# Loading of the hot-table ids at kernel start: one small DMA to four partitions, then a VectorE spread across each quadrant

A Trainium2 kernel in raw Bass, reviewed for correctness before it was run.

## The reference

~~~python
import numpy as np
import jax
import jax.numpy as jnp
def _softmax(x, axis=-1):
    return jax.nn.softmax(x, axis=axis)
def _gelu(x):
    return jax.nn.gelu(x, approximate=True)
def _silu(x):
    return jax.nn.silu(x)
def _sigmoid(x):
    return jax.nn.sigmoid(x)
def _layernorm(x, axis=-1, eps=1e-05):
    m = jnp.mean(x, axis=axis, keepdims=True)
    v = jnp.var(x, axis=axis, keepdims=True)
    return (x - m) / jnp.sqrt(v + eps)
def _scatter_add(tgt, idx, src, axis=0):
    return tgt.at[idx].add(src)
def _segment_sum(src, seg, n):
    return jax.ops.segment_sum(src, seg, n)
kernel_name = 'mk_dlrm_tower_d1_rec_r8_325c94'
def setup_inputs(seed: int=0):
    np.random.seed(seed)
    _w = jnp.asarray
    def _rec_inputs():
        import jax
        import jax.numpy as jnp
        _tk = jax.random.key(seed)
        dense_ctx = jax.random.normal(jax.random.fold_in(_tk, 190), (2048, 16), jnp.float32)
        ids = jnp.stack([jax.random.randint(jax.random.fold_in(_tk, 200 + f), (2048,), 0, v, jnp.int32) for f, v in enumerate([12500, 1250, 1250, 125000, 1250, 12500, 125000, 1000, 1000, 125000, 12500, 1250, 12500, 1250, 1000, 1250, 1250, 1250, 1250, 1250, 1000, 1000, 1250, 1000, 1250, 12500, 12500, 1250, 1250, 12500, 1250, 1000, 1000, 1000, 1000, 1250, 1250, 1000, 1000, 1250])], axis=1)
        tbl_0 = 0.05 * jax.random.normal(jax.random.fold_in(_tk, 500 + 0), (12500, 64), jnp.float32)
        tbl_1 = 0.05 * jax.random.normal(jax.random.fold_in(_tk, 500 + 1), (1250, 64), jnp.float32)
        tbl_2 = 0.05 * jax.random.normal(jax.random.fold_in(_tk, 500 + 2), (1250, 64), jnp.float32)
        tbl_3 = 0.05 * jax.random.normal(jax.random.fold_in(_tk, 500 + 3), (125000, 64), jnp.float32)
        tbl_4 = 0.05 * jax.random.normal(jax.random.fold_in(_tk, 500 + 4), (1250, 64), jnp.float32)
        tbl_5 = 0.05 * jax.random.normal(jax.random.fold_in(_tk, 500 + 5), (12500, 64), jnp.float32)
        tbl_6 = 0.05 * jax.random.normal(jax.random.fold_in(_tk, 500 + 6), (125000, 64), jnp.float32)
        tbl_7 = 0.05 * jax.random.normal(jax.random.fold_in(_tk, 500 + 7), (1000, 64), jnp.float32)
        tbl_8 = 0.05 * jax.random.normal(jax.random.fold_in(_tk, 500 + 8), (1000, 64), jnp.float32)
        tbl_9 = 0.05 * jax.random.normal(jax.random.fold_in(_tk, 500 + 9), (125000, 64), jnp.float32)
        tbl_10 = 0.05 * jax.random.normal(jax.random.fold_in(_tk, 500 + 10), (12500, 64), jnp.float32)
        tbl_11 = 0.05 * jax.random.normal(jax.random.fold_in(_tk, 500 + 11), (1250, 64), jnp.float32)
        tbl_12 = 0.05 * jax.random.normal(jax.random.fold_in(_tk, 500 + 12), (12500, 64), jnp.float32)
        tbl_13 = 0.05 * jax.random.normal(jax.random.fold_in(_tk, 500 + 13), (1250, 64), jnp.float32)
        tbl_14 = 0.05 * jax.random.normal(jax.random.fold_in(_tk, 500 + 14), (1000, 64), jnp.float32)
        tbl_15 = 0.05 * jax.random.normal(jax.random.fold_in(_tk, 500 + 15), (1250, 64), jnp.float32)
        tbl_16 = 0.05 * jax.random.normal(jax.random.fold_in(_tk, 500 + 16), (1250, 64), jnp.float32)
        tbl_17 = 0.05 * jax.random.normal(jax.random.fold_in(_tk, 500 + 17), (1250, 64), jnp.float32)
        tbl_18 = 0.05 * jax.random.normal(jax.random.fold_in(_tk, 500 + 18), (1250, 64), jnp.float32)
        tbl_19 = 0.05 * jax.random.normal(jax.random.fold_in(_tk, 500 + 19), (1250, 64), jnp.float32)
        tbl_20 = 0.05 * jax.random.normal(jax.random.fold_in(_tk, 500 + 20), (1000, 64), jnp.float32)
        tbl_21 = 0.05 * jax.random.normal(jax.random.fold_in(_tk, 500 + 21), (1000, 64), jnp.float32)
        tbl_22 = 0.05 * jax.random.normal(jax.random.fold_in(_tk, 500 + 22), (1250, 64), jnp.float32)
        tbl_23 = 0.05 * jax.random.normal(jax.random.fold_in(_tk, 500 + 23), (1000, 64), jnp.float32)
        tbl_24 = 0.05 * jax.random.normal(jax.random.fold_in(_tk, 500 + 24), (1250, 64), jnp.float32)
        tbl_25 = 0.05 * jax.random.normal(jax.random.fold_in(_tk, 500 + 25), (12500, 64), jnp.float32)
        tbl_26 = 0.05 * jax.random.normal(jax.random.fold_in(_tk, 500 + 26), (12500, 64), jnp.float32)
        tbl_27 = 0.05 * jax.random.normal(jax.random.fold_in(_tk, 500 + 27), (1250, 64), jnp.float32)
        tbl_28 = 0.05 * jax.random.normal(jax.random.fold_in(_tk, 500 + 28), (1250, 64), jnp.float32)
        tbl_29 = 0.05 * jax.random.normal(jax.random.fold_in(_tk, 500 + 29), (12500, 64), jnp.float32)
        tbl_30 = 0.05 * jax.random.normal(jax.random.fold_in(_tk, 500 + 30), (1250, 64), jnp.float32)
        tbl_31 = 0.05 * jax.random.normal(jax.random.fold_in(_tk, 500 + 31), (1000, 64), jnp.float32)
        tbl_32 = 0.05 * jax.random.normal(jax.random.fold_in(_tk, 500 + 32), (1000, 64), jnp.float32)
        tbl_33 = 0.05 * jax.random.normal(jax.random.fold_in(_tk, 500 + 33), (1000, 64), jnp.float32)
        tbl_34 = 0.05 * jax.random.normal(jax.random.fold_in(_tk, 500 + 34), (1000, 64), jnp.float32)
        tbl_35 = 0.05 * jax.random.normal(jax.random.fold_in(_tk, 500 + 35), (1250, 64), jnp.float32)
        tbl_36 = 0.05 * jax.random.normal(jax.random.fold_in(_tk, 500 + 36), (1250, 64), jnp.float32)
        tbl_37 = 0.05 * jax.random.normal(jax.random.fold_in(_tk, 500 + 37), (1000, 64), jnp.float32)
        tbl_38 = 0.05 * jax.random.normal(jax.random.fold_in(_tk, 500 + 38), (1000, 64), jnp.float32)
        tbl_39 = 0.05 * jax.random.normal(jax.random.fold_in(_tk, 500 + 39), (1250, 64), jnp.float32)
        _rk = jax.random.fold_in(_tk, 7)
        W_top1 = 0.0354441 * jax.random.normal(jax.random.fold_in(_tk, 801), (796, 512), jnp.float32)
        W_top2 = 0.0441942 * jax.random.normal(jax.random.fold_in(_tk, 802), (512, 256), jnp.float32)
        W_top3 = 0.0625 * jax.random.normal(jax.random.fold_in(_tk, 803), (256, 1), jnp.float32)
        b_top1 = jnp.zeros((512,), jnp.float32)
        b_top2 = jnp.zeros((256,), jnp.float32)
        return (dense_ctx, ids, tbl_0, tbl_1, tbl_2, tbl_3, tbl_4, tbl_5, tbl_6, tbl_7, tbl_8, tbl_9, tbl_10, tbl_11, tbl_12, tbl_13, tbl_14, tbl_15, tbl_16, tbl_17, tbl_18, tbl_19, tbl_20, tbl_21, tbl_22, tbl_23, tbl_24, tbl_25, tbl_26, tbl_27, tbl_28, tbl_29, tbl_30, tbl_31, tbl_32, tbl_33, tbl_34, tbl_35, tbl_36, tbl_37, tbl_38, tbl_39, W_top1, b_top1, W_top2, b_top2, W_top3)
    dense_ctx, ids, tbl_0, tbl_1, tbl_2, tbl_3, tbl_4, tbl_5, tbl_6, tbl_7, tbl_8, tbl_9, tbl_10, tbl_11, tbl_12, tbl_13, tbl_14, tbl_15, tbl_16, tbl_17, tbl_18, tbl_19, tbl_20, tbl_21, tbl_22, tbl_23, tbl_24, tbl_25, tbl_26, tbl_27, tbl_28, tbl_29, tbl_30, tbl_31, tbl_32, tbl_33, tbl_34, tbl_35, tbl_36, tbl_37, tbl_38, tbl_39, W_top1, b_top1, W_top2, b_top2, W_top3 = _rec_inputs()
    def _L0_rec_setup():
        import jax, jax.numpy as jnp
        import numpy as np
        def _pair_indices(num_fields):
            i_idx, j_idx = np.triu_indices(num_fields, k=1)
            return (jnp.asarray(i_idx), jnp.asarray(j_idx))
        key = jax.random.key(seed)
        k1, k2 = jax.random.split(key)
        B, F, D = (256, 40, 64)
        P = F * (F - 1) // 2
        x = jax.random.normal(k1, (B, F, D), dtype=jnp.float32)
        W = jax.random.normal(k2, (P, D, D), dtype=jnp.float32) * (1.0 / np.sqrt(D))
        return {'x': x, 'W': W}
    _L0_rec_all = _L0_rec_setup()
    _L0_rec_in = {k: v for k, v in _L0_rec_all.items() if k in ('W',)}
    del _L0_rec_all
    return {'dense_ctx': dense_ctx, 'ids': ids, 'tbl_0': tbl_0, 'tbl_1': tbl_1, 'tbl_2': tbl_2, 'tbl_3': tbl_3, 'tbl_4': tbl_4, 'tbl_5': tbl_5, 'tbl_6': tbl_6, 'tbl_7': tbl_7, 'tbl_8': tbl_8, 'tbl_9': tbl_9, 'tbl_10': tbl_10, 'tbl_11': tbl_11, 'tbl_12': tbl_12, 'tbl_13': tbl_13, 'tbl_14': tbl_14, 'tbl_15': tbl_15, 'tbl_16': tbl_16, 'tbl_17': tbl_17, 'tbl_18': tbl_18, 'tbl_19': tbl_19, 'tbl_20': tbl_20, 'tbl_21': tbl_21, 'tbl_22': tbl_22, 'tbl_23': tbl_23, 'tbl_24': tbl_24, 'tbl_25': tbl_25, 'tbl_26': tbl_26, 'tbl_27': tbl_27, 'tbl_28': tbl_28, 'tbl_29': tbl_29, 'tbl_30': tbl_30, 'tbl_31': tbl_31, 'tbl_32': tbl_32, 'tbl_33': tbl_33, 'tbl_34': tbl_34, 'tbl_35': tbl_35, 'tbl_36': tbl_36, 'tbl_37': tbl_37, 'tbl_38': tbl_38, 'tbl_39': tbl_39, 'W_top1': W_top1, 'b_top1': b_top1, 'W_top2': W_top2, 'b_top2': b_top2, 'W_top3': W_top3, 'L0_rec_W': _L0_rec_in['W']}
def reference(dense_ctx, ids, tbl_0, tbl_1, tbl_2, tbl_3, tbl_4, tbl_5, tbl_6, tbl_7, tbl_8, tbl_9, tbl_10, tbl_11, tbl_12, tbl_13, tbl_14, tbl_15, tbl_16, tbl_17, tbl_18, tbl_19, tbl_20, tbl_21, tbl_22, tbl_23, tbl_24, tbl_25, tbl_26, tbl_27, tbl_28, tbl_29, tbl_30, tbl_31, tbl_32, tbl_33, tbl_34, tbl_35, tbl_36, tbl_37, tbl_38, tbl_39, W_top1, b_top1, W_top2, b_top2, W_top3, L0_rec_W):
    import jax
    import jax.numpy as jnp
    def _L0_rec_ref(x, W):
        import jax, jax.numpy as jnp
        import numpy as np
        def _pair_indices(num_fields):
            i_idx, j_idx = np.triu_indices(num_fields, k=1)
            return (jnp.asarray(i_idx), jnp.asarray(j_idx))
        B, F, D = x.shape
        i_idx, j_idx = _pair_indices(F)
        vi = x[:, i_idx, :]
        vj = x[:, j_idx, :]
        viW = jnp.einsum('bpd,pde->bpe', vi, W)
        out = jnp.einsum('bpe,bpe->bp', viW, vj)
        return out
    e = jnp.stack([tbl_0[ids[:, 0]], tbl_1[ids[:, 1]], tbl_2[ids[:, 2]], tbl_3[ids[:, 3]], tbl_4[ids[:, 4]], tbl_5[ids[:, 5]], tbl_6[ids[:, 6]], tbl_7[ids[:, 7]], tbl_8[ids[:, 8]], tbl_9[ids[:, 9]], tbl_10[ids[:, 10]], tbl_11[ids[:, 11]], tbl_12[ids[:, 12]], tbl_13[ids[:, 13]], tbl_14[ids[:, 14]], tbl_15[ids[:, 15]], tbl_16[ids[:, 16]], tbl_17[ids[:, 17]], tbl_18[ids[:, 18]], tbl_19[ids[:, 19]], tbl_20[ids[:, 20]], tbl_21[ids[:, 21]], tbl_22[ids[:, 22]], tbl_23[ids[:, 23]], tbl_24[ids[:, 24]], tbl_25[ids[:, 25]], tbl_26[ids[:, 26]], tbl_27[ids[:, 27]], tbl_28[ids[:, 28]], tbl_29[ids[:, 29]], tbl_30[ids[:, 30]], tbl_31[ids[:, 31]], tbl_32[ids[:, 32]], tbl_33[ids[:, 33]], tbl_34[ids[:, 34]], tbl_35[ids[:, 35]], tbl_36[ids[:, 36]], tbl_37[ids[:, 37]], tbl_38[ids[:, 38]], tbl_39[ids[:, 39]]], axis=1)
    z = _L0_rec_ref(e, L0_rec_W)
    z = z.reshape(z.shape[0], -1)
    h = jnp.concatenate([z, dense_ctx], axis=1)
    h = jnp.maximum(h @ W_top1 + b_top1, 0.0)
    h = jnp.maximum(h @ W_top2 + b_top2, 0.0)
    y = h @ W_top3
    return y
_drawn_inputs = setup_inputs
def setup_inputs(seed=0):
    import zlib
    import numpy as np
    out = dict(_drawn_inputs(seed))
    spreads = {'b_top1': (0.0, 0.1), 'b_top2': (0.0, 0.1)}
    factors = {}
    for name, (base, spread) in spreads.items():
        noise = np.random.default_rng([zlib.crc32(name.encode()), seed]).standard_normal(out[name].shape)
        drawn = base * np.exp(spread * noise) if base else spread * noise
        out[name] = jnp.asarray(drawn.astype(out[name].dtype))
    for name, factor in factors.items():
        out[name] = (out[name] * factor).astype(out[name].dtype)
    return out
~~~

## The kernel before

This version passed the check below.

~~~python
import concourse.bass as bass
import concourse.mybir as mybir
import numpy as np
from contextlib import ExitStack
B, F, D, DENSE = 2048, 40, 64, 16
N1, N2 = 512, 256
P128 = 128
SIZES = (512, 512, 512, 512)
GROUPS = len(SIZES)
GB = max(SIZES)
FIRST_ROW = [sum(SIZES[:_g]) for _g in range(GROUPS)]
TILES = [_s // P128 for _s in SIZES]
PAIRS = F // 2
JP = 4
J0 = PAIRS - JP
B_ROWS = 16
B_PAIRS = 2 * B_ROWS * 2 * JP
ORDER = list(range(F))
for _a, _b in ((31, 35), (23, 36), (21, 39)):
    ORDER[_a], ORDER[_b] = _b, _a
HOT_ROWS, HOT_TILES = 125, 8
HOT_IDS, HOT_TABLES = J0, J0 + 2 * JP
def row_items(k):
    last = J0 if k < B_ROWS else PAIRS
    out = [("b", k)] if k < B_ROWS else []
    out += [("a", k, jp) for jp in range(last - 1, k, -1)]
    return out + ([("d", k)] if k % 4 == 0 else [])
A_US, DVE_US, ACT_US, HOT_US = 1.33, 1.15, 3.83, 42.0
RAMP_TO, A_LAST = 10, 8
def ramp_units(a_items, b_items):
    here = {k: max(HOT_US, 14.0 + 10.4 * (J0 - k)) for k in range(PAIRS)}
    out, a, i, now, act = [], 0, 0, HOT_US, HOT_US
    while a_items[a][1] >= RAMP_TO:
        a_here, b_here = here[a_items[a][1]], here[b_items[i][1]]
        if b_here <= now and act <= now + DVE_US:
            out.append((b_items[i], True))
            i, act, now = i + 1, max(act, now + DVE_US) + ACT_US, now + DVE_US
        elif a_here <= now:
            out.append((a_items[a], False))
            a, now = a + 1, now + A_US
        elif b_here <= now:
            out.append((b_items[i], False))
            i, now = i + 1, now + 2 * DVE_US
        else:
            now = min(a_here, b_here)
    a0, i0 = a, i
    apart = (len(a_items) - A_LAST - a0) / (len(b_items) - i0)
    while a < len(a_items) or i < len(b_items):
        if i < len(b_items) and a >= a0 + apart * (i - i0) and b_items[i][1] >= a_items[a][1]:
            out.append((b_items[i], i % 6 != 5))
            i += 1
        else:
            out.append((a_items[a], False))
            a += 1
    return out
def group_units(g):
    a_items = [item for k in reversed(range(PAIRS)) for item in row_items(k) if item[0] != "b"]
    b_items = [("b", k, t) for k in reversed(range(B_ROWS)) for t in range(TILES[g])]
    if g == 0:
        return [item for item, _ in ramp_units(a_items, b_items)]
    out, i = [], 0
    for a, item in enumerate(a_items):
        out.append(item)
        while i < len(b_items) and a >= 3 + 1.86 * i:
            out.append(b_items[i])
            i += 1
    return out
GROUP_UNITS = [group_units(_g) for _g in range(GROUPS)]
U0 = [sum(len(_u) for _u in GROUP_UNITS[:_g]) for _g in range(GROUPS + 1)]
UNITS = [(_g, _u) for _g in range(GROUPS) for _u in GROUP_UNITS[_g]]
TOTAL = len(UNITS)
A_AT = [_n for _n in range(TOTAL) if UNITS[_n][1][0] != "b"]
B_AT = [_n for _n in range(TOTAL) if UNITS[_n][1][0] == "b"]
A_INDEX = {_n: _a for _a, _n in enumerate(A_AT)}
B_INDEX = {_n: _b for _b, _n in enumerate(B_AT)}
A_ITEMS = [_u for _u in GROUP_UNITS[0] if _u[0] != "b"]
A_COUNT = len(A_ITEMS)
QUADS = (A_COUNT + 1) // 2
D_AT = [_n for _n in range(TOTAL) if UNITS[_n][1][0] == "d"]
PART = 32
PART_ENDS = (QUADS - 2 * PART, QUADS - PART, QUADS)
ZT = 2 * len(PART_ENDS) + 1
ZB_TILE = ZT - 2
H2 = ZB_TILE - 2
DENSE_ROW = 16
RAMP_SUMS = [_act for _u, _act in ramp_units(A_ITEMS, [_u for _u in GROUP_UNITS[0] if _u[0] == "b"]) if _u[0] == "b"]
B0 = [sum(B_ROWS * _t for _t in TILES[:_g]) for _g in range(GROUPS + 1)]
def z_part(q):
    part = sum(q >= end for end in PART_ENDS)
    return part, q - (PART_ENDS[part - 1] if part else 0)
def z_place(block, half):
    part, at = z_part(block // 4)
    if part == 0:
        return 32 * (block % 4) + at + PART_ENDS[0] * half, 0
    return 32 * (block % 4) + at, 2 * part - 1 + half
def quad_units(q):
    g, x = divmod(q, QUADS)
    return [A_AT[g * A_COUNT + a] for a in range(2 * x, min(2 * x + 2, A_COUNT))]
def quads_before(a):
    if a < P_SLOTS:
        return 0
    g, x = divmod(a - P_SLOTS, A_COUNT)
    return g * QUADS + x // 2 + 1
def strip_ends(x, strip):
    if x == QUADS - 2 and A_COUNT % 2:
        return strip > 1
    return x + 1 in PART_ENDS
def unit_pairs(item):
    k = item[1]
    if item[0] == "d":
        return [(0, 1, 2 * k, 2 * k + 1, False, 0), (0, 0, 2 * k + 2, 2 * k + 3, True, 1),
                (1, 0, 2 * k + 4, 2 * k + 5, False, 0), (1, 1, 2 * k + 6, 2 * k + 7, True, 1)]
    return [(b, h, 2 * k + b, 2 * item[2] + h, False, b) for b in range(2) for h in range(2)]
def on_act(i):
    if i < len(RAMP_SUMS):
        return RAMP_SUMS[i]
    return i % 6 != 5
def on_pool(i):
    return i >= len(RAMP_SUMS) and not on_act(i)
def act_sums(i):
    return sum(on_act(x) for x in range(i))
def pool_sums(i):
    return sum(on_pool(x) for x in range(i))
def dve_sums(i):
    return i - act_sums(i) - pool_sums(i)
def v_slot(g, k):
    return 2 * J0 + k - J0 if k >= J0 else g % 2 * J0 + k
U_SLOTS, P_SLOTS, PB_SLOTS, STAGE_SLOTS = 3, 8, 3, 4
HOT_SLOTS = P_SLOTS
LAG = 3
MLP_STEPS = N1 // P128 + N2 // P128 + 1
W_COLS, WB_COLS = 2 * D, 2 * JP * D
CHUNK, W_SLOTS = 10 * W_COLS, 3
def w_layout(g):
    at, place = 0, {}
    for unit in GROUP_UNITS[g]:
        item = unit[:2] if unit[0] == "b" else unit
        if item in place:
            continue
        cols = WB_COLS if item[0] == "b" else W_COLS
        if at % CHUNK + cols > CHUNK:
            at += CHUNK - at % CHUNK
        place[item] = at
        at += cols
    return place, -(-at // CHUNK)
W_PLACES = [w_layout(_g) for _g in range(min(GROUPS, 2))]
W_LOADS = [W_PLACES[min(_g, 1)][1] for _g in range(GROUPS)]
CHUNKS = [(_g, _x) for _g in range(GROUPS) for _x in range(W_LOADS[_g])]
W_SETS = [0, W_LOADS[0], W_LOADS[0] + W_LOADS[1]]
def w_of(n):
    g, unit = UNITS[n]
    at = W_PLACES[min(g, 1)][0][unit[:2] if unit[0] == "b" else unit]
    return sum(W_LOADS[:g]) + at // CHUNK, at % CHUNK
W_LAST = {}
for _n in range(TOTAL):
    W_LAST[w_of(_n)[0]] = _n
J_LAST = [max(_n for _n in range(TOTAL) if UNITS[_n][0] == _g and UNITS[_n][1][1] >= J0) for _g in range(GROUPS)]
def gathers(m):
    return 0 if m < JP else 2 * TILES[m // PAIRS]
def stage_index(m):
    g, r = divmod(m, PAIRS)
    return g * (PAIRS - JP) + r - JP
def ring_count(m):
    g, r = divmod(m, PAIRS)
    if r < JP:
        return sum(gathers(x * PAIRS + r) for x in range(g + 1))
    return sum(gathers(x) for x in range(m + 1)
               if x % PAIRS >= JP and (stage_index(m) - stage_index(x)) % STAGE_SLOTS == 0)
RUN_END, TIES_US, RAMP_UNITS = JP + 4, 40.0, 60
HOT_STEPS = [("tr", 0, 0)] + [s for _r in range(1, JP) for s in (("tr", 0, _r), ("back", 0, _r - 1))] + [("back", 0, JP - 1)]
MLP_APART = 10
def red_at(q):
    late = 1.9 if q % QUADS == PART_ENDS[0] else 0
    return min(quad_units(q)[-1] + LAG + 0.1 + late, TOTAL - 0.4 + 0.0001 * q)
def ztr_at(g):
    return B_AT[B0[g + 1] - 1] + 7.2
def mlp_at(g, m):
    at = red_at((g + 1) * QUADS - 1)
    return at + 0.01 * (m + 1) if g == GROUPS - 1 else int(at) + 8.6 + MLP_APART * m
def pair_needed(step):
    return step[1] * PAIRS + PAIRS - 1 - UNITS[step[2]][1][1]
def mix_at(n):
    g, (_, k) = UNITS[n]
    free = quads_before(A_INDEX[n])
    return max(n - 4, TR_UNIT[g * PAIRS + PAIRS - 1 - k] + 0.31, red_at(free - 1) + 0.01 if free else 0)
def tr_before(m):
    before = stage_index(m) - STAGE_SLOTS
    if m % PAIRS < JP or before < 0:
        return 0
    return before // (PAIRS - JP) * PAIRS + before % (PAIRS - JP) + JP + 1
def stage_free(m, transposed):
    return transposed >= tr_before(m) and (m % PAIRS or m < 2 * PAIRS or transposed >= 0)
SUM_US = 3.0
STEP_US = {"main": 0.885, "red": 0.885, "tr": 0.65, "ztr": 1.0}
GATHER_US, PAUSE_US, REST_US, LAND_US = 1.25, 0.2, 0.6, 6.0
SPACE_US = (1.5, 1.6, 1.7, 1.8)
def step_us(step):
    if step[0] == "mlp":
        return 6.15 if step[2] < 4 else 3.6 if step[2] < 6 else 0.7
    return STEP_US[step[0]]
def schedule():
    steps = [(n, ("main", UNITS[n][0], n)) for n in range(TOTAL)]
    steps += [(red_at(q), ("red", *divmod(q, QUADS))) for q in range(GROUPS * QUADS)]
    steps += [(ztr_at(g), ("ztr", g, 0)) for g in range(GROUPS)]
    steps += [(mlp_at(g, m), ("mlp", g, m)) for g in range(GROUPS) for m in range(MLP_STEPS)]
    steps = [s for _, s in sorted(steps, key=lambda x: x[0])]
    landed, end = {}, 5.0
    for m in range(RUN_END):
        end += gathers(m) * (GATHER_US + PAUSE_US)
        landed[m] = end + 2.2
    owed, sums = [], []
    out, marks, count, now, due, pair = list(HOT_STEPS), [], {"main": 0, "red": 0, "mlp": 0, "ztr": 0}, HOT_US, TIES_US, JP
    issued, pool = RUN_END, end
    for at, step in enumerate(steps):
        if step[0] == "main":
            need = pair_needed(step)
            while pair <= need:
                while pair not in landed:
                    marks.append(None)
                    due = max(due, now) + GATHER_US + REST_US
                    pool = max(pool + GATHER_US, due)
                    if len(marks) == sum(gathers(m) for m in range(RUN_END, issued + 1)):
                        landed[issued] = pool + LAND_US
                        issued += 1
                now = max(now, landed[pair]) + STEP_US["tr"] + (1.3 if pair == need else 0)
                out.append(("tr", *divmod(pair, PAIRS)))
                pair += 1
        if pair < issued and landed[pair] <= now and (pair < 2 * PAIRS or count["main"] >= U0[pair // PAIRS - 1] + 4):
            out.append(("tr", *divmod(pair, PAIRS)))
            now += STEP_US["tr"]
            pair += 1
        out.append(step)
        now += step_us(step)
        count[step[0]] += 1
        if step[0] == "main" and UNITS[step[2]][1][0] == "b" and on_pool(B_INDEX[step[2]]):
            owed.append((now + 2.0, B_INDEX[step[2]]))
        while owed and owed[0][0] <= now:
            sums.append((owed.pop(0)[1], len(marks)))
            pool = max(pool, now) + SUM_US
        room = int(step_us(steps[at + 1]) / 1.9) if at + 1 < len(steps) else 0
        room = max(room, 1 + int((now - due) / SPACE_US[0]) if count["main"] < RAMP_UNITS else 0)
        if due > now + (0.9 if room > 1 else 0):
            continue
        for extra in range(max(room, 1)):
            if issued == GROUPS * PAIRS or step[0] == "ztr" or not stage_free(issued, pair):
                break
            marks.append(None if extra else (step[0], count[step[0]]))
            if count["main"] < RAMP_UNITS:
                pool, due = max(pool + GATHER_US + PAUSE_US, now), due + SPACE_US[0]
            else:
                pool = max(pool + GATHER_US, now + 1.9 * extra)
                if extra + 1 >= room:
                    due = max(now + 1.9 * extra - 1.0, due) + SPACE_US[issued // PAIRS]
            if len(marks) == sum(gathers(m) for m in range(RUN_END, issued + 1)):
                landed[issued] = pool + LAND_US
                issued += 1
    sums += [(i, len(marks)) for _, i in owed]
    return out, marks, sums
PE_STEPS, GATHER_MARKS, POOL_SUMS = schedule()
TR_UNIT, _units = [], 0
for _s in PE_STEPS:
    if _s[0] == "main":
        _units += 1
    elif _s[0] == "tr":
        TR_UNIT.append(_units - 0.5 + 0.0001 * len(TR_UNIT))
U_USES = [s for s in PE_STEPS if s[0] != "red"]
U_AT = {s: k for k, s in enumerate(U_USES)}
def act_order():
    steps = [(TR_UNIT[m] + 0.3, ("v", *divmod(m, PAIRS))) for m in range(GROUPS * PAIRS)]
    steps += [(TR_UNIT[min(r + 1, JP - 1)] + 0.30005 + 0.00001 * r, ("vn", 0, r)) for r in range(JP)]
    steps += [(red_at(g * QUADS + end - 1) + 0.00001, ("z", g, p)) for g in range(GROUPS)
              for p, end in enumerate(PART_ENDS) if p]
    steps += [(red_at(g * QUADS + PART_ENDS[0] - 1) + 0.00001, ("z0", g, 0)) for g in range(GROUPS)]
    steps += [(B_AT[i] + 1.5 + 0.2 * j, ("sum", i, j)) for i in range(len(B_AT)) if on_act(i) for j in range(4 * JP)]
    steps += [(ztr_at(g) + 0.00001, ("zb", g, 0)) for g in range(GROUPS)]
    steps += [(mix_at(n), ("mix", UNITS[n][0], n)) for n in D_AT]
    steps += [(mlp_at(g, m) + 0.00001, ("mlp", g, m)) for g in range(GROUPS) for m in range(MLP_STEPS)]
    return [s for _, s in sorted(steps, key=lambda x: x[0])]
ACT_STEPS = act_order()
Z_STEPS = [s for s in ACT_STEPS if s[0] in ("z", "zb")]
Z_COUNT = {s: n + 1 for n, s in enumerate(Z_STEPS)}
Z0_BEFORE = {quad_units(_g * QUADS + PART_ENDS[0] - 1)[-1] + LAG + 1: _g for _g in range(GROUPS)}
def z0_tile(g):
    return ZT if g % 2 else 0
def z_tiles(step):
    return (ZB_TILE, ZB_TILE + 1) if step[0] == "zb" else (2 * step[2] - 1, 2 * step[2])
def build(nc, ids, ids_hot, tables, dense_t, w_units, w1, b1, w2, b2, w3, y):
    fp32, i32 = mybir.dt.float32, mybir.dt.int32
    ALU = mybir.AluOpType
    ACT = mybir.ActivationFunctionType
    AX = mybir.AxisListType
    ctx = ExitStack()
    with ctx:
        def sb(name, shape, dt=fp32):
            return ctx.enter_context(nc.sbuf_tensor(name, shape, dt))
        def sem(name):
            return ctx.enter_context(nc.semaphore(name))
        V = sb("V", [P128, 2 * J0 + JP, GB])
        VN = sb("VN", [P128, 2, GB // P128, WB_COLS])
        wf = sb("wf", [P128, W_SLOTS, CHUNK])
        P = sb("P", [P128, P_SLOTS, 2, GB])
        PB = sb("PB", [P128, PB_SLOTS, 2, WB_COLS])
        zB = sb("zB", [P128, GB // P128, B_PAIRS])
        z = sb("z", [P128, ZT + 1, GB])
        w1s = sb("w1s", [P128, ZT, N1])
        w2s = sb("w2s", [P128, N1 // P128, N2])
        w3s = sb("w3s", [P128, N2 // P128])
        b1s = sb("b1s", [P128, N1 // P128])
        b2s = sb("b2s", [P128, N2 // P128])
        h1 = sb("h1", [P128, N1 // P128, GB])
        stage = sb("stage", [P128, STAGE_SLOTS, GB // P128, P128])
        idx = sb("idx", [P128, B // P128, F], i32)
        ident = sb("ident", [P128, P128])
        sel = sb("sel", [P128, 63])
        ranks = sb("ranks", [P128, HOT_TILES])
        rest = sb("rest", [P128, 512])
        Ups = ctx.enter_context(nc.psum_tensor("Ups", [P128, U_SLOTS, 2, 512], fp32))
        Zps = ctx.enter_context(nc.psum_tensor("Zps", [P128, 2, 512], fp32))
        idx_loaded = sem("idx_loaded")
        rested = sem("rested")
        consts_loaded = sem("consts_loaded")
        ranks_made = sem("ranks_made")
        hot_loaded = [sem(f"hot_loaded{n}") for n in range(JP)]
        hot_made = sem("hot_made")
        hot_read = sem("hot_read")
        back_done = sem("back_done")
        vn_done = sem("vn_done")
        ident_zeroed = sem("ident_zeroed")
        ident_ready = sem("ident_ready")
        sel_zeroed = sem("sel_zeroed")
        sel_ready = sem("sel_ready")
        gathered = [sem(f"gathered{n}") for n in range(STAGE_SLOTS)]
        natural = [sem(f"natural{n}") for n in range(JP)]
        wf_loaded = [sem(f"wf_loaded{n}") for n in range(W_SLOTS)]
        dense_loaded = sem("dense_loaded")
        tr_done = sem("tr_done")
        main_done = sem("main_done")
        red_done = sem("red_done")
        ztr_done = sem("ztr_done")
        mlp_done = sem("mlp_done")
        mul_done = sem("mul_done")
        sums_act = sem("sums_act")
        sums_dve = sem("sums_dve")
        sums_pool = sem("sums_pool")
        halved = sem("halved")
        z0_copied = sem("z0_copied")
        z0_done = sem("z0_done")
        v_done = sem("v_done")
        mixed = sem("mixed")
        z_done = sem("z_done")
        mlp_out = sem("mlp_out")
        y_written = sem("y_written")
        block = ctx.enter_context(nc.Block())
        def wait(eng, s, value):
            if value > 0:
                eng.wait_ge(s, value)
        def natural_rows(m, t):
            g, r = divmod(m, PAIRS)
            if r < JP:
                at = P128 * (JP - 1 - r)
                return VN[:, g % 2, t, at:at + P128]
            return stage[:, stage_index(m) % STAGE_SLOTS, t, :]
        def landed(m):
            r = m % PAIRS
            return natural[r] if r < JP else gathered[stage_index(m) % STAGE_SLOTS]
        def hot(n):
            return P[:HOT_ROWS, n % HOT_SLOTS, :, :]
        @block.sync
        def _(sp):
            sp.dma_start(idx[:, :, :], ids).then_inc(idx_loaded, 16)
            for r in range(JP):
                j = 2 * (JP - 1 - r)
                sp.dma_start(V[:HOT_ROWS, HOT_IDS + j:HOT_IDS + j + 2, :].bitcast(i32),
                             ids_hot[j:j + 2, :].partition_broadcast(HOT_ROWS)).then_inc(hot_loaded[r], 16)
                for f in range(2):
                    sp.dma_start(V[:HOT_ROWS, HOT_TABLES + j + f, :],
                                 tables[ORDER[2 * J0 + j + f]].rearrange("(p k) e -> p (k e)", k=HOT_TILES)
                                 ).then_inc(hot_loaded[r], 16)
            for c, (group, load) in enumerate(CHUNKS):
                if c == W_SLOTS:
                    for dst, src in (
                        (w1s[:, :, :], w1),
                        (w2s[:, :, :], w2.rearrange("(k p) n -> p k n", p=P128)),
                        (w3s[:, :], w3),
                        (b1s[:, :], b1),
                        (b2s[:, :], b2),
                    ):
                        sp.dma_start(dst, src).then_inc(consts_loaded, 16)
                if c >= W_SLOTS:
                    sp.wait_ge(main_done, W_LAST[c - W_SLOTS] + 1)
                for g in range(GROUPS):
                    if c == w_of(J_LAST[g])[0] + 4:
                        sp.wait_ge(z0_done, g + 1)
                        sp.dma_start(z[DENSE_ROW:DENSE_ROW + DENSE, z0_tile(g), :SIZES[g]],
                                     dense_t[:, FIRST_ROW[g]:FIRST_ROW[g] + SIZES[g]]).then_inc(dense_loaded, 16)
                x = W_SETS[min(group, 1)] + load
                sp.dma_start(wf[:, c % W_SLOTS, :], w_units[:, x * CHUNK:(x + 1) * CHUNK]
                             ).then_inc(wf_loaded[c % W_SLOTS], 16)
            sp.wait_ge(y_written, 16 * GROUPS)
        @block.gpsimd
        def _(pool):
            pool.memset(ident[:, :], 0.0).then_inc(ident_zeroed, 1)
            pool.wait_ge(ident_zeroed, 1)
            pool.affine_select(out=ident[:, :], in_=ident[:, :], compare_op=ALU.not_equal, fill=1.0, base=0,
                               pattern=[[-1, P128]], channel_multiplier=1).then_inc(ident_ready, 1)
            pool.iota(ranks[:, :], pattern=[[1, HOT_TILES]], base=0, channel_multiplier=HOT_TILES,
                      allow_small_or_imprecise_dtypes=True).then_inc(ranks_made, 1)
            pool.wait_ge(idx_loaded, 16)
            pool.wait_ge(ident_ready, 1)
            marks, rests, issued, summed = iter(GATHER_MARKS), 0, 0, 0
            def row_sums(i):
                n = B_AT[i]
                g, (_, k, t) = UNITS[n]
                at = 4 * JP * (B_ROWS - 1 - k)
                pool.wait_ge(mul_done, n + 1)
                wait(pool, ztr_done, g)
                p = PB[:, i % PB_SLOTS, :, :].rearrange("p b (j e) -> p (b j) e", e=D)
                adds = 5 * pool_sums(i)
                for s in range(6):
                    e = D >> s + 1
                    if s:
                        pool.wait_ge(halved, adds + s)
                    if s < 5:
                        pool.tensor_tensor(p[:, :, :e], p[:, :, :e], p[:, :, e:2 * e], ALU.add).then_inc(halved, 1)
                pool.tensor_tensor(zB[:, t, at:at + 4 * JP], p[:, :, 0], p[:, :, 1], ALU.add).then_inc(sums_pool, 1)
            for m in range(JP, GROUPS * PAIRS):
                g, r = divmod(m, PAIRS)
                if r == 0 and g > 1:
                    pool.wait_ge(mul_done, U0[g - 1])
                wait(pool, tr_done, tr_before(m))
                for t in range(TILES[g]):
                    for f in range(2):
                        while m >= RUN_END and summed < len(POOL_SUMS) and POOL_SUMS[summed][1] <= issued:
                            row_sums(POOL_SUMS[summed][0])
                            summed += 1
                        issued += m >= RUN_END
                        mark = next(marks) if m >= RUN_END else None
                        if mark:
                            kind, count = mark
                            pool.wait_ge({"main": main_done, "red": red_done, "mlp": mlp_done}[kind], count)
                        elif (m, t, f) > (JP, 0, 0):
                            rests += 1
                            pool.memset(rest[:, :] if m >= PAIRS else rest[:, :P128], 0.0).then_inc(rested, 1)
                            pool.wait_ge(rested, rests)
                        field = ORDER[2 * (PAIRS - 1 - r) + f]
                        pool.indirect_dma_start(
                            out=natural_rows(m, t)[:, D * f:D * f + D], out_offset=None, in_=tables[field][:, :],
                            in_offset=bass.IndirectOffsetOnAxis(
                                ap=idx[:, FIRST_ROW[g] // P128 + t, field:field + 1], axis=0),
                        ).then_inc(landed(m), 16)
            for i, _ in POOL_SUMS[summed:]:
                row_sums(i)
        @block.scalar
        def _(act):
            for step in ACT_STEPS:
                kind, g, x = step
                if kind == "sum":
                    n = B_AT[g]
                    (group, (_, k, t)), (b, j) = UNITS[n], divmod(x, 2 * JP)
                    at = 4 * JP * (B_ROWS - 1 - k) + x
                    if x == 0:
                        act.wait_ge(mul_done, n + 1)
                        wait(act, ztr_done, group)
                    p = PB[:, g % PB_SLOTS, b, D * j:D * j + D]
                    last = act.activation(p, p, ACT.Copy, accum_out=zB[:, t, at:at + 1])
                    if x == 4 * JP - 1:
                        last.then_inc(sums_act, 1)
                    continue
                rows = SIZES[g]
                if kind == "v":
                    slot = U_AT[("tr", g, x)] % U_SLOTS
                    act.wait_ge(tr_done, g * PAIRS + x + 1)
                    if x < JP and g:
                        act.wait_ge(mul_done, J_LAST[g - 1] + 1)
                    if x >= JP and g > 1:
                        act.wait_ge(mul_done, U0[g - 1])
                    act.copy(V[:, v_slot(g, PAIRS - 1 - x), :rows], Ups[:, slot, 0, :rows]).then_inc(v_done, 1)
                elif kind == "vn":
                    slot = U_AT[("back", 0, x)] % U_SLOTS
                    at = P128 * (JP - 1 - x)
                    act.wait_ge(back_done, x + 1)
                    act.copy(VN[:, 0, :, at:at + P128],
                             Ups[:, slot, 0, :].rearrange("p (t e) -> p t e", e=P128)).then_inc(vn_done, 1)
                elif kind == "mix":
                    k, a = UNITS[x][1][1], A_INDEX[x]
                    act.wait_ge(v_done, g * PAIRS + PAIRS - k)
                    wait(act, red_done, quads_before(a))
                    lo, hi = slice(0, D), slice(D, 2 * D)
                    for to, b, source, at in ((hi, 0, hi, k), (lo, 0, lo, k + 1), (lo, 1, hi, k + 2), (hi, 1, lo, k + 3)):
                        last = act.copy(P[to, a % P_SLOTS, b, :rows], V[source, v_slot(g, at), :rows])
                    last.then_inc(mixed, 1)
                elif kind == "z0":
                    act.wait_ge(red_done, g * QUADS + PART_ENDS[0])
                    if g > 1:
                        act.wait_ge(mlp_done, (g - 2) * MLP_STEPS + 4)
                    act.copy(z[:, z0_tile(g), :rows], Zps[:, 0, :rows]).then_inc(z0_copied, 1)
                elif kind == "z":
                    act.wait_ge(red_done, g * QUADS + PART_ENDS[x])
                    if g:
                        act.wait_ge(mlp_done, (g - 1) * MLP_STEPS + 4)
                    if g and 2 * x - 1 == H2:
                        act.wait_ge(y_written, 16 * g)
                    act.copy(z[:, 2 * x - 1:2 * x + 1, :rows], Zps[:, :, :rows]).then_inc(z_done, 1)
                elif kind == "zb":
                    slot = U_AT[("ztr", g, 0)] % U_SLOTS
                    act.wait_ge(ztr_done, g + 1)
                    if g:
                        act.wait_ge(mlp_done, (g - 1) * MLP_STEPS + 4)
                    act.copy(z[:, ZB_TILE:ZB_TILE + 2, :rows], Ups[:, slot, :, :rows]).then_inc(z_done, 1)
                else:
                    slot = U_AT[("mlp", g, x)] % U_SLOTS
                    out = Ups[:, slot, 0, :rows]
                    if g == 0 and x == 0:
                        act.wait_ge(consts_loaded, 16 * 5)
                    act.wait_ge(mlp_done, g * MLP_STEPS + x + 1)
                    if x < 4:
                        act.activation(h1[:, x, :rows], out, ACT.Relu, bias=b1s[:, x:x + 1]).then_inc(mlp_out, 1)
                    elif x < 6:
                        act.activation(z[:, H2 + x - 4, :rows], out, ACT.Relu, bias=b2s[:, x - 4:x - 3]
                                       ).then_inc(mlp_out, 1)
                    else:
                        act.copy(z[:, H2, :P128], out[:, :P128]).then_inc(mlp_out, 1)
                        act.wait_ge(mlp_out, (g + 1) * MLP_STEPS)
                        act.dma_start(y[FIRST_ROW[g]:FIRST_ROW[g] + rows, :].rearrange("(t n) o -> t (n o)", n=P128),
                                      z[0:P128:32, H2, :P128]).then_inc(y_written, 16)
        @block.vector
        def _(dve):
            dve.memset(sel[:, :], 0.0).then_inc(sel_zeroed, 1)
            dve.wait_ge(sel_zeroed, 1)
            dve.memset(sel[:, 31:32], 1.0).then_inc(sel_ready, 1)
            dve.wait_ge(ranks_made, 1)
            for r in range(JP):
                j = HOT_IDS + 2 * (JP - 1 - r)
                dve.wait_ge(hot_loaded[r], 16 * 3)
                for x in range(HOT_TILES):
                    n = HOT_TILES * r + x
                    before, last = divmod(n - HOT_SLOTS, HOT_TILES)
                    if n >= HOT_SLOTS and last == HOT_TILES - 1:
                        dve.wait_ge(tr_done, before + 1)
                    elif n >= HOT_SLOTS:
                        dve.wait_ge(hot_read, (HOT_TILES - 1) * before + last + 1)
                    dve.tensor_scalar(hot(n), V[:HOT_ROWS, j:j + 2, :].bitcast(i32), ranks[:HOT_ROWS, x:x + 1], None,
                                      ALU.is_equal).then_inc(hot_made, 1)
            def row_sums(n):
                g, (_, k, t) = UNITS[n]
                i = B_INDEX[n]
                at = 4 * JP * (B_ROWS - 1 - k)
                dve.wait_ge(mul_done, n + 1)
                wait(dve, ztr_done, g)
                dve.tensor_reduce(zB[:, t, at:at + 4 * JP],
                                  PB[:, i % PB_SLOTS, :, :].rearrange("p b (j e) -> p (b j) e", e=D), AX.X, ALU.add
                                  ).then_inc(sums_dve, 1)
            owed = None
            for n in range(TOTAL):
                g, unit = UNITS[n]
                rows, slot, k = SIZES[g], U_AT[("main", g, n)] % U_SLOTS, unit[1]
                dve.wait_ge(main_done, n + 1)
                if unit[0] == "b":
                    i = B_INDEX[n] - PB_SLOTS
                    if i >= 0 and on_act(i):
                        dve.wait_ge(sums_act, act_sums(i + 1))
                    elif i >= 0 and on_pool(i):
                        dve.wait_ge(sums_pool, pool_sums(i + 1))
                    elif i >= 0:
                        dve.wait_ge(sums_dve, dve_sums(i + 1))
                    if B_INDEX[n] == 0:
                        dve.wait_ge(vn_done, JP)
                    v = VN[:, g % 2, unit[2]:unit[2] + 1, :].to_broadcast([P128, 2, WB_COLS])
                    dve.tensor_tensor(PB[:, B_INDEX[n] % PB_SLOTS, :, :], Ups[:, slot, :, :], v, ALU.mult
                                      ).then_inc(mul_done, 1)
                else:
                    p = P[:, A_INDEX[n] % P_SLOTS, :, :rows]
                    if unit[0] == "d":
                        v = p
                        dve.wait_ge(mixed, D_AT.index(n) + 1)
                    else:
                        jp = v_slot(g, unit[2])
                        v = V[:, jp:jp + 1, :rows].to_broadcast([P128, 2, rows])
                        wait(dve, red_done, quads_before(A_INDEX[n]))
                    dve.tensor_tensor(p, Ups[:, slot, :, :rows], v, ALU.mult).then_inc(mul_done, 1)
                if owed is not None:
                    row_sums(owed)
                owed = None
                if unit[0] == "b" and not on_act(B_INDEX[n]) and not on_pool(B_INDEX[n]):
                    owed = n
                if n in Z0_BEFORE:
                    g = Z0_BEFORE[n]
                    z0 = z[:, z0_tile(g), :SIZES[g]]
                    dve.wait_ge(z0_copied, g + 1)
                    dve.tensor_tensor(z0, Zps[:, 1, :SIZES[g]], z0, ALU.add).then_inc(z0_done, 1)
        @block.tensor
        def _(pe):
            pe.wait_ge(ident_ready, 1)
            pe.wait_ge(sel_ready, 1)
            def wait_slot(step):
                at = U_AT[step] - U_SLOTS
                if at < 0:
                    return
                kind, g, x = U_USES[at]
                if kind == "main":
                    pe.wait_ge(mul_done, x + 1)
                elif kind == "tr":
                    pe.wait_ge(v_done, g * PAIRS + x + 1)
                elif kind == "back":
                    pe.wait_ge(vn_done, x + 1)
                elif kind == "ztr":
                    pe.wait_ge(z_done, Z_COUNT[("zb", g, 0)])
                else:
                    pe.wait_ge(mlp_out, g * MLP_STEPS + x + 1)
            for step in PE_STEPS:
                kind, g, x = step
                size = SIZES[g]
                if kind != "red":
                    wait_slot(step)
                    slot = U_AT[step] % U_SLOTS
                if kind == "tr" and (g, x) < (0, JP):
                    j = HOT_TABLES + 2 * (JP - 1 - x)
                    pe.wait_ge(hot_loaded[x], 16 * 3)
                    for c in range(HOT_TILES):
                        n = HOT_TILES * x + c
                        pe.wait_ge(hot_made, n + 1)
                        for f in range(2):
                            last = pe.matmul(Ups[D * f:D * f + D, slot, 0, :], V[:HOT_ROWS, j + f, D * c:D * c + D],
                                             hot(n)[:, f, :], start=c == 0, stop=c == HOT_TILES - 1)
                        if c < HOT_TILES - 1:
                            last.then_inc(hot_read, 1)
                    last.then_inc(tr_done, 1)
                elif kind == "back":
                    pe.wait_ge(v_done, x + 1)
                    for t in range(TILES[0]):
                        last = pe.transpose(Ups[:, slot, 0, P128 * t:P128 * (t + 1)],
                                            V[:, v_slot(0, PAIRS - 1 - x), P128 * t:P128 * (t + 1)], ident[:, :])
                    last.then_inc(back_done, 1)
                elif kind == "tr":
                    m = g * PAIRS + x
                    pe.wait_ge(landed(m), 16 * ring_count(m))
                    for t in range(TILES[g]):
                        last = pe.transpose(Ups[:, slot, 0, P128 * t:P128 * (t + 1)], natural_rows(m, t), ident[:, :])
                    last.then_inc(tr_done, 1)
                elif kind == "main":
                    unit = UNITS[x][1]
                    k = unit[1]
                    c, at = w_of(x)
                    pe.wait_ge(wf_loaded[c % W_SLOTS], 16 * (c // W_SLOTS + 1))
                    pe.wait_ge(v_done, g * PAIRS + PAIRS - k)
                    for strip in range(4):
                        out = slice(32 * strip, 32 * strip + 32)
                        for b in range(2):
                            rows = slice(D * b, D * b + D)
                            if unit[0] == "b":
                                r0 = P128 * unit[2] + 32 * strip
                                last = pe.matmul(Ups[out, slot, b, :], V[rows, v_slot(g, k), r0:r0 + 32],
                                                 wf[rows, c % W_SLOTS, at:at + WB_COLS], start=True, stop=True)
                            else:
                                bank, pair = b, k
                                if unit[0] == "d":
                                    bank = int(b == strip // 2)
                                    pair = k + 2 * bank + b
                                last = pe.matmul(Ups[out, slot, bank, :size],
                                                 wf[rows, c % W_SLOTS, at + 32 * strip:at + 32 * strip + 32],
                                                 V[rows, v_slot(g, pair), :size], start=True, stop=True)
                    last.then_inc(main_done, 1)
                elif kind == "red":
                    part, at = z_part(x)
                    units = quad_units(g * QUADS + x)
                    pe.wait_ge(mul_done, units[-1] + 1)
                    if at == 0:
                        if part == 1:
                            pe.wait_ge(z0_done, g + 1)
                        else:
                            copied = ("z", g, part - 1) if part else ("z", g - 1, len(PART_ENDS) - 1)
                            wait(pe, z_done, Z_COUNT.get(copied, 0))
                    for strip in range(2 * len(units)):
                        a = A_INDEX[units[strip // 2]]
                        out = slice(32 * strip, 32 * strip + 32)
                        for h in range(2):
                            rows = slice(D * h, D * h + D)
                            to = at if part else at + PART_ENDS[0] * h
                            last = pe.matmul(Zps[out, h, :size], sel[rows, 31 - to:63 - to],
                                             P[rows, a % P_SLOTS, strip % 2, :size],
                                             start=at == 0, stop=strip_ends(x, strip))
                    last.then_inc(red_done, 1)
                elif kind == "ztr":
                    pe.wait_ge(sums_act, act_sums(B0[g + 1]))
                    pe.wait_ge(sums_dve, dve_sums(B0[g + 1]))
                    wait(pe, sums_pool, pool_sums(B0[g + 1]))
                    for h in range(2):
                        for t in range(TILES[g]):
                            last = pe.transpose(Ups[:, slot, h, P128 * t:P128 * (t + 1)],
                                                zB[:, t, P128 * h:P128 * (h + 1)], ident[:, :])
                    last.then_inc(ztr_done, 1)
                elif x < 4:
                    if x == 0:
                        pe.wait_ge(consts_loaded, 16 * 5)
                        pe.wait_ge(dense_loaded, 16 * (g + 1))
                    ready = [s for s in Z_STEPS if s[1] == g]
                    tiles = [(None, z0_tile(g))] + [(s, k) for s in ready for k in z_tiles(s)]
                    for n, (s, k) in enumerate(tiles):
                        if x == 0 and s:
                            pe.wait_ge(z_done, Z_COUNT[s])
                        last = pe.matmul(Ups[:, slot, 0, :size], w1s[:, k % ZT, P128 * x:P128 * (x + 1)], z[:, k, :size],
                                         start=n == 0, stop=n == ZT - 1)
                    last.then_inc(mlp_done, 1)
                elif x < 6:
                    for k in range(4):
                        if x == 4:
                            pe.wait_ge(mlp_out, g * MLP_STEPS + k + 1)
                        last = pe.matmul(Ups[:, slot, 0, :size], w2s[:, k, P128 * (x - 4):P128 * (x - 3)],
                                         h1[:, k, :size], start=k == 0, stop=k == 3)
                    last.then_inc(mlp_done, 1)
                else:
                    for k in range(2):
                        pe.wait_ge(mlp_out, g * MLP_STEPS + 5 + k)
                        for t in range(TILES[g]):
                            last = pe.matmul(Ups[32 * t:32 * t + 1, slot, 0, :P128], w3s[:, k:k + 1],
                                             z[:, H2 + k, P128 * t:P128 * (t + 1)], start=k == 0, stop=k == 1)
                    last.then_inc(mlp_done, 1)
def kernel(**inputs):
    import concourse.bacc as bacc
    from concourse.bass_utils import run_bass_kernel_spmd
    W = np.asarray(inputs["L0_rec_W"])
    W1 = np.asarray(inputs["W_top1"])
    first = {}
    for i in range(F):
        first[i] = sum(F - 1 - a for a in range(i)) - i - 1
    def pair(a, b):
        i, j = min(ORDER[a], ORDER[b]), max(ORDER[a], ORDER[b])
        return first[i] + j, ORDER[a] > ORDER[b]
    wu = np.zeros((2, D, W_SETS[-1] * CHUNK), W.dtype)
    w1 = np.zeros((P128, ZT, N1), W1.dtype)
    for g, (places, _) in enumerate(W_PLACES):
        for item, at in places.items():
            at += W_SETS[g] * CHUNK
            if item[0] == "b":
                for b in range(2):
                    for j in range(2 * JP):
                        n, swapped = pair(2 * item[1] + b, 2 * J0 + j)
                        wu[b, :, at + D * j:at + D * j + D] = W[n].T if swapped else W[n]
            else:
                for _, half, i, j, turned, rows in unit_pairs(item):
                    n, swapped = pair(i, j)
                    wu[rows, :, at + D * half:at + D * half + D] = W[n].T if turned != swapped else W[n]
    for n, item in enumerate(A_ITEMS):
        for block, half, i, j, _, _ in unit_pairs(item):
            row, tile = z_place(2 * n + block, half)
            w1[row, tile] = W1[pair(i, j)[0]]
    for k in range(B_ROWS):
        for b in range(2):
            for j in range(2 * JP):
                at = 4 * JP * (B_ROWS - 1 - k) + 2 * JP * b + j
                w1[at % P128, ZB_TILE + at // P128] = W1[pair(2 * k + b, 2 * J0 + j)[0]]
    pairs = F * (F - 1) // 2
    w1[DENSE_ROW:DENSE_ROW + DENSE, 0] = W1[pairs:]
    arrays = {
        "ids_hot": np.ascontiguousarray(np.asarray(inputs["ids"])[:GB, ORDER[2 * J0:]].T),
        "ids": np.ascontiguousarray(np.asarray(inputs["ids"]).reshape(B // P128, P128, F).transpose(1, 0, 2)),
        "dense_t": np.ascontiguousarray(np.asarray(inputs["dense_ctx"]).T),
        "w_units": wu.reshape(P128, W_SETS[-1] * CHUNK),
        "w1": w1,
        "b1": np.ascontiguousarray(np.asarray(inputs["b_top1"]).reshape(-1, P128).T),
        "w2": np.ascontiguousarray(inputs["W_top2"]),
        "b2": np.ascontiguousarray(np.asarray(inputs["b_top2"]).reshape(-1, P128).T),
        "w3": np.ascontiguousarray(np.asarray(inputs["W_top3"]).reshape(-1, P128).T),
    }
    for f in range(F):
        arrays[f"tbl_{f}"] = np.ascontiguousarray(inputs[f"tbl_{f}"])
    nc = bacc.Bacc("TRN2", target_bir_lowering=False, num_devices=1)
    t = {k: nc.dram_tensor(k, a.shape, mybir.dt.from_np(a.dtype), kind="ExternalInput").ap()
         for k, a in arrays.items()}
    y = nc.dram_tensor("y", [B, 1], mybir.dt.float32, kind="ExternalOutput").ap()
    build(nc, t["ids"], t["ids_hot"], [t[f"tbl_{f}"] for f in range(F)], t["dense_t"], t["w_units"], t["w1"], t["b1"],
          t["w2"], t["b2"], t["w3"], y)
    r = run_bass_kernel_spmd(nc, [arrays], core_ids=[0])
    return r.results[0]["y"]
~~~

## The change

The one-hot start of group 0 needs eight rows of 512 ids on 125 partitions. Four DMAs used to write those rows to all 125 partitions. This version sends the ids once to partitions 0, 32, 64 and 96, and VectorE copies each quadrant's first partition to its other 31 with `stream_shuffle`, one pair of fields at a time. The start then moves far fewer bytes by DMA, and the hot tables queue behind a short transfer.

~~~diff
--- before.py
+++ after.py
@@ -319,8 +319,10 @@
         idx_loaded = sem("idx_loaded")
         rested = sem("rested")
         consts_loaded = sem("consts_loaded")
         ranks_made = sem("ranks_made")
+        ids_loaded = sem("ids_loaded")
+        ids_spread = sem("ids_spread")
         hot_loaded = [sem(f"hot_loaded{n}") for n in range(JP)]
         hot_made = sem("hot_made")
         hot_read = sem("hot_read")
         back_done = sem("back_done")
@@ -366,13 +368,13 @@
         def hot(n):
             return P[:HOT_ROWS, n % HOT_SLOTS, :, :]
         @block.sync
         def _(sp):
+            sp.dma_start(V[0:P128:32, HOT_IDS:HOT_TABLES, :].bitcast(i32),
+                         ids_hot.partition_broadcast(4)).then_inc(ids_loaded, 16)
             sp.dma_start(idx[:, :, :], ids).then_inc(idx_loaded, 16)
             for r in range(JP):
                 j = 2 * (JP - 1 - r)
-                sp.dma_start(V[:HOT_ROWS, HOT_IDS + j:HOT_IDS + j + 2, :].bitcast(i32),
-                             ids_hot[j:j + 2, :].partition_broadcast(HOT_ROWS)).then_inc(hot_loaded[r], 16)
                 for f in range(2):
                     sp.dma_start(V[:HOT_ROWS, HOT_TABLES + j + f, :],
                                  tables[ORDER[2 * J0 + j + f]].rearrange("(p k) e -> p (k e)", k=HOT_TILES)
                                  ).then_inc(hot_loaded[r], 16)
@@ -530,9 +532,14 @@
             dve.memset(sel[:, 31:32], 1.0).then_inc(sel_ready, 1)
             dve.wait_ge(ranks_made, 1)
             for r in range(JP):
                 j = HOT_IDS + 2 * (JP - 1 - r)
-                dve.wait_ge(hot_loaded[r], 16 * 3)
+                if r == 0:
+                    dve.wait_ge(ids_loaded, 16)
+                spread = V[:, j:j + 2, :].bitcast(i32)
+                dve.stream_shuffle(spread, spread, [0] * 32).then_inc(ids_spread, 1)
+                dve.wait_ge(ids_spread, r + 1)
+                dve.wait_ge(hot_loaded[r], 16 * 2)
                 for x in range(HOT_TILES):
                     n = HOT_TILES * r + x
                     before, last = divmod(n - HOT_SLOTS, HOT_TILES)
                     if n >= HOT_SLOTS and last == HOT_TILES - 1:
@@ -614,9 +621,9 @@
                     wait_slot(step)
                     slot = U_AT[step] % U_SLOTS
                 if kind == "tr" and (g, x) < (0, JP):
                     j = HOT_TABLES + 2 * (JP - 1 - x)
-                    pe.wait_ge(hot_loaded[x], 16 * 3)
+                    pe.wait_ge(hot_loaded[x], 16 * 2)
                     for c in range(HOT_TILES):
                         n = HOT_TILES * x + c
                         pe.wait_ge(hot_made, n + 1)
                         for f in range(2):
~~~

## The check

The check is the build for the chip, then a run in the instruction-level simulator with its race detector on. The run must end, and the outputs must be finite and agree with the reference within bounds. The ways it can end:

A. it passes
B. a data race: two accesses to the same memory (SBUF, PSUM or DRAM) that nothing orders, a PSUM bank conflict among them
C. a semaphore race: a wait that different increments can meet, or an increment or clear that is not ordered with a wait and can change what the wait sees
D. deadlock or hang: instructions wait on each other for ever, whether the build finds the cycle, the simulator stops, or the run times out
E. NaN or inf turns up in an output or on the way
F. wrong values: finite, but they differ from the reference by more than the check allows
G. a read of memory that was never written or still holds another tile's data, or an access out of bounds
H. the build refuses the kernel: no space, an operand or instruction that the hardware rules do not allow, or a check of the builder such as low-precision accumulation
I. the chip stops the program with an error

## The review, before the run

**Shapes of the new DMA.** `V[0:P128:32, HOT_IDS:HOT_TABLES, :]` has HOT_IDS = 16 and HOT_TABLES = 24, so it is [4, 8, 512]. `ids_hot` is `ids[:512, ORDER[32:]].T`, which is [8, 512], and `partition_broadcast(4)` makes it [4, 8, 512]. The partition step of 32 is in the leading dim, which a DMA may have. The `y` store already reads `z[0:P128:32, H2, :P128]` the same way. Only the source repeats elements.

**Row order.** Slot `HOT_IDS + c` receives row c of `ids_hot`. The old code put rows `j:j + 2` in slots `HOT_IDS + j:HOT_IDS + j + 2`, so the layout is unchanged. VectorE's `j = HOT_IDS + 2 * (JP - 1 - r)` still selects the right pair.

**Shuffle result.** The mask `[0] * 32` applies in each quadrant, so partitions 0–31 take partition 0, 32–63 take 32, and so on. Each source partition holds the same ids. All 128 partitions end up correct and `V[:HOT_ROWS, j:j + 2, :]` reads 125 of them. The in-place form is harmless because partition 0 maps to itself, so even a partition-by-partition copy cannot destroy its source.

**Uninitialised reads.** This place deserves the least trust. `spread = V[:, j:j + 2, :].bitcast(i32)` covers 128 partitions, of which 124 have never been written. The fill is NaN as fp32, but the operand is int32, so no NaN exists in that view. The mask selects none of those partitions, and the output holds only ids. A check that rejects any input byte never written would object; a NaN-based one does not.

**Dtype.** Source and destination are both int32. Ids of these tables are below 1000, so even a pass through fp32 is exact. The `is_equal` compare against `ranks` is unchanged.

**DMA to shuffle.** `dve.wait_ge(ids_loaded, 16)` at r = 0 covers the single DMA that writes all eight slots. The later shuffles follow on the same engine.

**Shuffle to compare.** The two are on one engine, so a wait is needed, and `dve.wait_ge(ids_spread, r + 1)` is present. There is one increment per trip: 1, 2, 3, 4 against waits for 1, 2, 3, 4.

**Counts on `hot_loaded`.** Each r now issues two table DMAs, so the total is 32. Both waiters, VectorE and TensorE, were changed to `16 * 2`. A leftover `16 * 3` would hang; none remains. TensorE reads only the table slots and the one-hots, so it needs no wait on the ids.

**Overlap between trips.** Shuffles use slots 22–23, 20–21, 18–19 and 16–17. The compares of the previous trip read another pair, and tables are in slots 24–31. Nothing overlaps.

**Later reuse of slots 16–31.** Group 0 uses slots 0–15 and 32–35. ScalarE first writes slots 16–31 in group 1, after `act.wait_ge(tr_done, g * PAIRS + x + 1)`. TensorE reaches those steps only after the hot matmuls, each of which waited on `hot_made`. The chain is shuffle, `ids_spread`, compare, `hot_made`, matmul, `tr_done`, copy. It also covers partitions 125–127, which the shuffle newly writes.

**Deadlock.** The ids DMA is first on the sync queue and waits for nothing. The first shuffle depends on it and on `ranks_made`. P slot recycling through `hot_read` and `tr_done` is untouched.

**Build.** `stream_shuffle` runs on SBUF with input and output in the same quadrants. The Trainium skill's GPSIMD Engine Reference limits only any-quadrant routing to 32 active partitions, and this mask stays within its quadrant. Because both operands are the same AP, their order in the call cannot matter. The remaining risk is a builder rule on int32, on the 3-D pattern or on in-place use. Two more semaphores bring the total to under 50.

**Not touched.** PSUM banks, matmul flags, the gather rings and the schedule are as in the passing version. No wait depends on timing.

Chances: A 88%, B 2%, C 1%, D 1%, E 1%, F 1%, G 2%, H 4%, I 0%.
Forecast: A

## The result

The version read memory that it had not written, or went out of bounds.

~~~text
RuntimeError: Attempt to read data for sbuf tensor V (id: 6) accessed memory that's partially uninitialized
~~~

## The repair

A later version passed the same check. Against the failing version:

~~~diff
--- before.py
+++ after.py
@@ -320,7 +320,8 @@
         rested = sem("rested")
         consts_loaded = sem("consts_loaded")
         ranks_made = sem("ranks_made")
-        ids_loaded = sem("ids_loaded")
+        ids_loaded = [sem(f"ids_loaded{n}") for n in range(2)]
+        ids_zeroed = sem("ids_zeroed")
         ids_spread = sem("ids_spread")
         hot_loaded = [sem(f"hot_loaded{n}") for n in range(JP)]
         hot_made = sem("hot_made")
@@ -369,11 +370,14 @@
             return P[:HOT_ROWS, n % HOT_SLOTS, :, :]
         @block.sync
         def _(sp):
-            sp.dma_start(V[0:P128:32, HOT_IDS:HOT_TABLES, :].bitcast(i32),
-                         ids_hot.partition_broadcast(4)).then_inc(ids_loaded, 16)
             sp.dma_start(idx[:, :, :], ids).then_inc(idx_loaded, 16)
             for r in range(JP):
                 j = 2 * (JP - 1 - r)
+                if r < 2:
+                    ends = (j, j + 2) if r == 0 else (0, j + 2)
+                    sp.wait_ge(ids_zeroed, r + 1)
+                    sp.dma_start(V[0:P128:32, HOT_IDS + ends[0]:HOT_IDS + ends[1], :].bitcast(i32),
+                                 ids_hot[ends[0]:ends[1], :].partition_broadcast(4)).then_inc(ids_loaded[r], 16)
                 for f in range(2):
                     sp.dma_start(V[:HOT_ROWS, HOT_TABLES + j + f, :],
                                  tables[ORDER[2 * J0 + j + f]].rearrange("(p k) e -> p (k e)", k=HOT_TILES)
@@ -527,14 +531,17 @@
                                       z[0:P128:32, H2, :P128]).then_inc(y_written, 16)
         @block.vector
         def _(dve):
+            first = HOT_TABLES - 2
+            dve.memset(V[:, first:HOT_TABLES, :], 0.0).then_inc(ids_zeroed, 1)
+            dve.memset(V[:, HOT_IDS:first, :], 0.0).then_inc(ids_zeroed, 1)
             dve.memset(sel[:, :], 0.0).then_inc(sel_zeroed, 1)
             dve.wait_ge(sel_zeroed, 1)
             dve.memset(sel[:, 31:32], 1.0).then_inc(sel_ready, 1)
             dve.wait_ge(ranks_made, 1)
             for r in range(JP):
                 j = HOT_IDS + 2 * (JP - 1 - r)
-                if r == 0:
-                    dve.wait_ge(ids_loaded, 16)
+                if r < 2:
+                    dve.wait_ge(ids_loaded[r], 16)
                 spread = V[:, j:j + 2, :].bitcast(i32)
                 dve.stream_shuffle(spread, spread, [0] * 32).then_inc(ids_spread, 1)
                 dve.wait_ge(ids_spread, r + 1)
~~~

## Which parts matter

Each of these was run through the same check:

- only the part of the repair at lines 372 to 373 (from `sp.dma_start(V[0:P128:32, HOT_IDS:HOT_TABLES, :].bitcast(i32),`) of the failing version: deadlocked ("DeadlockException: Deadlock detected! / simulate(): machine quiescent with 53 timeline(s) still parked — deadlock: /   core 0 I-3225: parked on SemWait { wait: SyncWait { sync_type: semaphore, id: 130, ant_name: Some("tr_done"), wait_mode: sem_ge_imm, wait_value: Some(1), wait_reg: None }, receive_overhead_ns: 8 }")
- the repair without its part at lines 377 to 377 (from `for f in range(2):`) of the failing version: deadlocked ("DeadlockException: Deadlock detected! / simulate(): machine quiescent with 53 timeline(s) still parked — deadlock: /   core 0 I-3225: parked on SemWait { wait: SyncWait { sync_type: semaphore, id: 132, ant_name: Some("tr_done"), wait_mode: sem_ge_imm, wait_value: Some(1), wait_reg: None }, receive_overhead_ns: 8 }")
- the repair without its part at lines 530 to 530 (from `dve.memset(sel[:, :], 0.0).then_inc(sel_zeroed, 1)`) of the failing version: deadlocked ("DeadlockException: Deadlock detected! / simulate(): machine quiescent with 18 timeline(s) still parked — deadlock: /   core 0 I-3229: parked on SemWait { wait: SyncWait { sync_type: semaphore, id: 132, ant_name: Some("tr_done"), wait_mode: sem_ge_imm, wait_value: Some(1), wait_reg: None }, receive_overhead_ns: 8 }")

## Why

**The cause.** Two lines cover different parts of V. The new DMA writes `V[0:P128:32, HOT_IDS:HOT_TABLES, :]`, that is partitions 0, 32, 64 and 96 of slots 16–23. The shuffle then takes `spread = V[:, j:j + 2, :].bitcast(i32)` as its input, which names all 128 partitions.

In the trip r = 0, j = 16 + 2 * 3 = 22, so the operand is slots 22 and 23. Of its 128 partitions, 4 have been written and 124 have not. Nothing earlier in the kernel writes those slots. That is the "partially uninitialized" of the message, and V is the tensor it names. The message gives no instruction. The shuffle is the only new reader of V, though, and the next readers of these slots, the compares, come after it on VectorE.

No ordering is at fault. `dve.wait_ge(ids_loaded, 16)` does hold the shuffle until the DMA has landed. The missing bytes have no writer at all. The mask `[0] * 32` and the int32 view did not save the read: the operand's access pattern counted, not the partitions that the mask selects. Whether the simulator keeps a mark per byte or recognises its fill pattern is not shown.

**What removes it.** The two memsets on VectorE, of `V[:, first:HOT_TABLES, :]` (slots 22–23) and `V[:, HOT_IDS:first, :]` (slots 16–21), write all 128 partitions of the eight slots. Every byte that a shuffle names then has a writer.

The memsets and the DMA write the same bytes on four partitions, so they need an order. `sp.wait_ge(ids_zeroed, r + 1)` gives it: the first memset before the DMA of rows 6–7, the second before the DMA of rows 0–5. `dve.wait_ge(ids_loaded[r], 16)` then orders each DMA before the shuffles. The trips r = 2 and r = 3 use slots from the second DMA.

The zeros reach no result. The mask takes the first partition of each quadrant, which the DMA has overwritten, and the shuffle overwrites the other 31. The repair therefore satisfies the check and leaves the computed ids as intended.

**What the part runs show.** All three deadlock, and each only shows that the parts depend on one another.

- With only lines 372–373 applied, the DMA is gone. VectorE stands at its wait on `ids_loaded`, ahead of its first shuffle and compare. TensorE's first step needs `hot_made`, which those compares raise, and raises `tr_done` only after its matmuls. ScalarE's first step waits for `tr_done` 1, the wait the message prints.
- Without the part at line 377 the chain is the same, with `ids_loaded[0]`.
- Without the memsets, the sync queue stands at `sp.wait_ge(ids_zeroed, r + 1)` in r = 0, ahead of the ids DMA. VectorE waits for `ids_loaded[0]`, which that DMA would raise.

**Not settled.** No run has the memsets and the ids DMA without the `ids_zeroed` wait; by the code that would leave two unordered writers of the same bytes (not run). Nor does any run show that two DMAs and two memsets are needed. One memset of slots 16–23, one wait and the original single DMA should be enough (not run). The split and the new place behind the `idx` load have no bearing on the unwritten read.

## On a chip

Probably only the checker objects: by the code, the mask `[0] * 32` copies the first partition of each quadrant, which the DMA has written, so the old bytes of the other 124 partitions are read and then overwritten. This rests on the code and on the repaired version's pass with zeros in those partitions; no chip run is shown.

## The review in hindsight

The review found the exact place, called it the one that "deserves the least trust", and counted the 124 unwritten partitions. It then gave G 2% and forecast A. The wrong step is the weight put on "the operand is int32, so no NaN exists in that view", followed by the choice of the second case in "A check that rejects any input byte never written would object; a NaN-based one does not." It took the check to be blind to unwritten int32 data and let the mask excuse the read. Neither was checked, and the first half of the last quotation already named the outcome.

The code gave a warning. The passing version wrote `V[:HOT_ROWS, …]` by DMA and read `V[:HOT_ROWS, …]`, exactly the 125 partitions that were loaded. The change broke that match, 4 written against 128 named, and no line in it writes the rest before the shuffle names it as input. With no line to close the suspicion, it should have decided the forecast.

The findings on DMA shape, row order, semaphore counts and the later reuse of slots 16–31 are not contradicted by any run.

## What to carry to other kernels

When a load is narrowed to a few partitions and an engine spreads the data from there, compare the partitions written with the partitions that the spreading instruction names as input. The simulator here refused the read although the shuffle's mask selected only written partitions and the view was int32. If the rest is filled by a memset first, order that memset before the DMA that writes the same bytes, and check that the DMA's wait and the memset's increment come together, since the wait without the memset deadlocked.
